# Transformer layer: normalised causal attention, then a rank-gated low-rank linear layer

A Trainium2 kernel in Tile, and a series of changes to it. Each change is traced through the code, then its result is given.

The `Order` object keeps a clock that each `mm` advances, and a heap of deferred steps that `pump` issues between matmuls; `in_order` then chains the instructions of every engine in that order. Each batch is normalised, split into fp16 high and low parts, transposed by SY, and multiplied on PE in three passes into the `mm` banks, while `softmax_block` and `av_block` use the `s` and `av` banks. `o_block` for a batch runs during the next batch, or inside pair 1 for the last one, and stores `x1`. `f_pair` then computes the second layer for two row tiles at a time with seven half-size block products, eight until `T4` is loaded, plus a gated low-rank term. A `tc.If` block repeats the whole computation without causal skipping when a row maximum is very low.

## The inputs

The reference program's inputs, by name, type and shape:

~~~text
L0_attn_x: float32 [8, 512, 1024]
L0_attn_w_qkv: float32 [1536, 1024]
L0_attn_b_qkv: float32 [1536]
L0_attn_w_o: float32 [1024, 512]
L0_attn_b_o: float32 [1024]
L0_ffn_W: float32 [1024, 1024]
L0_ffn_b: float32 [1024]
L0_ffn_A: float32 [64, 1024]
L0_ffn_B: float32 [1024, 64]
L0_ffn_gate_w: float32 [4, 1024]
L0_ffn_gate_b: float32 [4]
~~~

## The kernel

This version passes the check below.

~~~python
import heapq
from contextlib import ExitStack
import concourse.bass as bass
import concourse.tile as tile
from concourse import mybir, bass_isa
from concourse._compat import with_exitstack
F32 = mybir.dt.float32
F16 = mybir.dt.float16
BF16 = mybir.dt.bfloat16
I32 = mybir.dt.int32
AF = mybir.ActivationFunctionType
ALU = mybir.AluOpType
AX = mybir.AxisListType
PSUM = bass.MemoryType.PSUM
DRAM = bass.MemoryType.DRAM
EPS = 1e-5
BIG = 1e30
TINY = 2.0 ** -20
ONE = 2.0 ** 14
MASKED = -10000.0
LOW = 9800.0
PASSES = ((0, 0), (0, 1), (1, 0))
class Order:
    def __init__(self):
        self.now = 0.0
        self.heap = []
        self.n = 0
    def at(self, t, fn):
        self.n += 1
        heapq.heappush(self.heap, (t, self.n, fn))
    def after(self, d, fn):
        self.at(self.now + d, fn)
    def pump(self):
        while self.heap and self.heap[0][0] <= self.now:
            heapq.heappop(self.heap)[2]()
    def skip(self):
        t, _, fn = heapq.heappop(self.heap)
        self.now = max(self.now, t)
        fn()
    def drain(self):
        while self.heap:
            self.skip()
    def until(self, ready):
        while not ready():
            self.skip()
    def run(self, gen):
        self.pump()
        for _ in gen:
            self.pump()
@with_exitstack
def kernel_body(
    ctx: ExitStack,
    tc: tile.TileContext,
    x: bass.AP,
    wqkv: bass.AP,
    bqkv: bass.AP,
    wo: bass.AP,
    bo: bass.AP,
    wf: bass.AP,
    bf: bass.AP,
    ag: bass.AP,
    bl: bass.AP,
    gb: bass.AP,
    jinv: bass.AP,
    rinv: bass.AP,
    out: bass.AP,
):
    nc = tc.nc
    P = 128
    NB, S, D = x.shape
    NT = S // P
    KC = D // P
    NP = 4
    R = 64
    G = 4
    S_STEP, AV_LAG, K_LAG = 22, 72, 18
    F0 = max(1, min(2, NB - 6))
    cp = ctx.enter_context(tc.tile_pool(name="const", bufs=1))
    wp = ctx.enter_context(tc.tile_pool(name="wts", bufs=1))
    fp = ctx.enter_context(tc.tile_pool(name="f4", bufs=1))
    hp = ctx.enter_context(tc.tile_pool(name="half", bufs=1))
    sp = ctx.enter_context(tc.tile_pool(name="small", bufs=4))
    dp = ctx.enter_context(tc.tile_pool(name="dram", bufs=1, space=DRAM))
    pmm = ctx.enter_context(tc.tile_pool(name="pmm", bufs=3, space=PSUM))
    ps2 = ctx.enter_context(tc.tile_pool(name="ps2", bufs=2, space=PSUM))
    pav = ctx.enter_context(tc.tile_pool(name="pav", bufs=1, space=PSUM))
    V, A, G_, PE, SY = nc.vector, nc.scalar, nc.gpsimd, nc.tensor, nc.sync
    uid = [0]
    def T(pool, shape, dt, tag, bufs=None):
        uid[0] += 1
        kw = {} if bufs is None else {"bufs": bufs}
        return pool.tile(shape, dt, tag=tag, name=f"{tag}_{uid[0]}", **kw)
    cols = cp.tile([P, 192], F32, tag="cols", name="cols")
    ncol = [0]
    def C(shape, dt=F32, name=None):
        if len(shape) == 2 and shape[1] <= 12:
            ncol[0] += shape[1]
            assert ncol[0] <= 192
            return cols[:, ncol[0] - shape[1] : ncol[0]]
        return cp.tile(shape, dt, tag=name, name=name)
    def stage(shape, tag="f4"):
        return T(fp, shape, F32, tag, {"f4": 3, "a32": 2, "xr": 2}[tag])
    def small(w, tag):
        return T(sp, [P, w], F32, tag)
    first = len(nc.cur_bb.bb.instructions)
    def in_order(first):
        last = {}
        info = mybir.DependencyInfo(mybir.DependencyClass.NoSync, mybir.DependencyReason.DATA)
        for ins in nc.cur_bb.bb.instructions[first:]:
            if ins.engine in last:
                tc.add_manual_dep(ins, last[ins.engine], info, reason="order of the work")
            last[ins.engine] = ins.name
    o = Order()
    after = o.after
    mask = C([P, S], BF16, "mask")
    G_.memset(mask, 0.0)
    G_.affine_select(
        out=mask[:, S - P :], in_=mask[:, S - P :], pattern=[[-1, P]],
        compare_op=ALU.is_ge, fill=-BIG, base=0, channel_multiplier=1,
    )
    mhalf = C([P, 2])
    G_.memset(mhalf, -0.5)
    bq_raw = C([P, 12])
    bq_abs = C([P, 12])
    def pow2_reduce(m):
        r = C([P, m.shape[1]])
        G_.partition_all_reduce(r, m, P, bass_isa.ReduceOp.max)
        return r
    def pow2(r):
        n = r.shape[1]
        V.tensor_scalar(r, r, TINY, None, ALU.max)
        p, i = C([P, n]), C([P, n])
        V.tensor_scalar(p.bitcast(I32), r.bitcast(I32), 0x7F800000, None, ALU.bitwise_and)
        V.tensor_scalar(i.bitcast(I32), p.bitcast(I32), -1, 254 << 23, ALU.mult, ALU.add)
        return p, i
    def absmax(dst, src):
        V.tensor_reduce(dst, src, AX.X, ALU.max, apply_absolute_value=True)
    def split(dst_hi, dst_lo, src, scale, eng=V):
        A.activation(dst_hi, src, AF.Copy, scale=scale)
        after(8, lambda: low_part(dst_lo, src, scale, dst_hi, eng))
    def low_part(lo, src, scale, hi, eng):
        if eng is G_:
            A.activation(src, src, AF.Copy, scale=scale)
            G_.tensor_tensor(lo, src, hi, ALU.subtract)
        else:
            V.scalar_tensor_tensor(lo, src, scale, hi, ALU.mult, ALU.subtract)
    def times(dst, src, s1, s2=None):
        if s2 is None:
            V.tensor_scalar(dst, src, s1, None, ALU.mult)
        else:
            V.tensor_scalar(dst, src, s1, s2, ALU.mult, ALU.mult)
    def fetch(src, d, fn, tag="f4", shape=(P, D)):
        st = stage(list(shape), tag)
        SY.dma_start(out=st, in_=src)
        after(d, lambda: fn(st))
    w = {}
    def new_weights():
        w["A"] = T(wp, [P, 2, KC, S], F16, "wA")
        w["B"] = T(wp, [P, 2, 4, KC, P], F16, "wB")
    def new_wC():
        w["C"] = T(wp, [P, 2, 4, KC, P], F16, "wC")
    new_weights()
    def new_wO():
        w["O"] = T(wp, [P, 2, NP, D], F16, "wO")
    new_wO()
    bq = C([P, 8])
    esc = C([P, NP])
    nesc = C([P, NP])
    bv = C([P, NP])
    sc_qk = C([P, 8])
    sc_v = C([P, 1])
    m_v = C([P, 4])
    inv = {}
    def load_x(b, t, tag="f4"):
        xt = stage([P, D], tag)
        SY.dma_start(out=xt, in_=x[b, t * P : (t + 1) * P, :])
        return xt
    def load_chunk(c, tag="f4", eng=SY):
        st = stage([P, KC, P], tag)
        eng.dma_start(out=st, in_=wqkv[c])
        return st
    def chunk_max(dst, st, c):
        absmax(dst, st.rearrange("p a b -> p (a b)"))
        V.tensor_tensor(dst, dst, bq_abs[:, c : c + 1], ALU.max)
    def w_qk(c):
        pair, isk = c % 4, c // 4
        wt = w["B"] if pair < 2 else w["C"]
        n = (pair % 2) * 2 + isk
        return wt[:, 0, n], wt[:, 1, n], sc_qk[:, c : c + 1]
    def split_hi(c, st):
        hi, _, scale = w_qk(c)
        A.activation(hi, st, AF.Copy, scale=scale)
    def split_lo(c, st, eng=V):
        hi, lo, scale = w_qk(c)
        low_part(lo, st, scale, hi, eng)
    def split_qk(c, st, eng=V):
        split_hi(c, st)
        after(8, lambda: split_lo(c, st, eng))
    def split_v(j, st):
        js = slice(j * P, (j + 1) * P)
        split(w["A"][:, 0, :, js], w["A"][:, 1, :, js], st, sc_v, G_ if j == 1 else V)
    def scale_qk(pair, r):
        p, i = pow2(r)
        cs = slice(pair, 8, 4)
        times(sc_qk[:, cs], i, 4.0)
        V.scalar_tensor_tensor(bq[:, cs], bq_raw[:, cs], 8.0, i, ALU.mult, ALU.mult)
        ps = slice(pair, pair + 1)
        times(esc[:, ps], p[:, 0:1], p[:, 1:2], 1.0 / 64)
        times(nesc[:, ps], esc[:, ps], -1.0)
    def prep_qk(pair, sts=None, d=24):
        m = C([P, 2])
        if sts is None:
            sts = [load_chunk(c, "xr") for c in (pair, 4 + pair)]
        def reduce():
            r = pow2_reduce(m)
            after(6, lambda: scale(r))
        def scale(r):
            scale_qk(pair, r)
            if pair == 2:
                new_wC()
            split_qk(pair, sts[0])
            after(6, lambda: split_qk(4 + pair, sts[1], G_))
        for j in range(2):
            after(d + 6 * j, lambda j=j: chunk_max(m[:, j : j + 1], sts[j], pair + 4 * j))
        after(d + 12, reduce)
    def prep_v(sts):
        m = C([P, 1])
        V.tensor_reduce(m, m_v, AX.X, ALU.max)
        r = pow2_reduce(m)
        def scale():
            _, i = pow2(r)
            inv["v"] = i
            times(sc_v, i, 4.0)
            times(bv, bq_raw[:, 8:12], i, 8.0)
            for j in range(4):
                after(2 + 5 * j, lambda j=j: split_v(j, sts[j]))
        after(3, scale)
    bo_s = C([P, D], F32, "bo_s")
    eps_a = C([P, 1])
    sc_o = C([P, 1])
    def split_o(d, step):
        for j in range(4):
            after(d + step * j, lambda j=j: fetch(
                wo[j], 36, lambda st: split(
                    w["O"][:, 0, j, :], w["O"][:, 1, j, :], st, sc_o, G_ if j % 2 else V
                )
            ))
    def prep_o():
        m4 = C([P, 4])
        def reduce():
            m = C([P, 1])
            V.tensor_reduce(m, m4, AX.X, ALU.max)
            after(6, lambda: scale(pow2_reduce(m)))
        def scale(r):
            def go():
                _, i = pow2(r)
                times(sc_o, i, 2.0 ** 13)
                sa = C([P, 1])
                times(sa, sc_o, inv["v"], 8.0)
                times(eps_a, sa, sa, EPS)
                after(20, lambda: times(bo_s, bo_s, sa))
            after(6, go)
        for j in range(4):
            after(30 * j, lambda j=j: fetch(wo[j], 36, lambda st: absmax(m4[:, j : j + 1], st)))
        after(136, reduce)
        SY.dma_start(out=bo_s, in_=bo.partition_broadcast(P))
        split_o(150, 30)
    def rstd_of(var, eps, mul, n=1):
        v = small(n, "lnv")
        if isinstance(eps, float):
            G_.tensor_scalar(v, var, eps, None, ALU.add)
        else:
            G_.tensor_tensor(v, var, eps, ALU.add)
        y = small(n, "lny")
        G_.tensor_tensor(y, v, mhalf[:, :n], ALU.pow)
        t = small(n, "lnt")
        G_.tensor_tensor(t, y, y, ALU.mult)
        G_.tensor_tensor(t, t, v, ALU.mult)
        G_.tensor_scalar(t, t, -0.5 * mul, 1.5 * mul, ALU.mult, ALU.add)
        rstd = small(n, "rstd")
        G_.tensor_tensor(rstd, y, t, ALU.mult)
        return rstd
    def bn_half(st6, k, src):
        V.bn_stats(st6[:, k, :], src)
    def bn_mv(st6, mv=None):
        if mv is None:
            mv = small(2, "mv")
        V.bn_aggr(mv, st6)
        return mv
    def new_st6():
        return T(sp, [P, 2, 6], F32, "st6")
    def ln_stats(xt, mv=None):
        st6 = new_st6()
        for k in range(2):
            bn_half(st6, k, xt[:, k * S : (k + 1) * S])
        return bn_mv(st6, mv)
    def normalise(xt, mv, rstd):
        V.tensor_scalar(xt, xt, mv[:, 0:1], rstd, ALU.subtract, ALU.mult)
    def new_hl(xt):
        hl = T(hp, [P, 2, D], F16, "hl", 2)
        A.copy(hl[:, 0, :], xt)
        return hl
    def ln_low(eng, hl, xt):
        eng.tensor_tensor(hl[:, 1, :], xt, hl[:, 0, :], ALU.subtract)
    def ln_T(hl, XT, t):
        for s in range(2):
            SY.dma_start_transpose(out=XT[:, s, :, t * P : (t + 1) * P], in_=hl[:, s, :])
    def ln_chain(xt, XT, t, mul, done):
        def s1():
            mv = ln_stats(xt)
            after(6, lambda: s2(mv))
        def s2(mv):
            rstd = rstd_of(mv[:, 1:2], EPS, mul)
            after(14, lambda: s3(mv, rstd))
        def s3(mv, rstd):
            normalise(xt, mv, rstd)
            after(6, s4)
        def s4():
            hl = new_hl(xt)
            after(8, lambda: s5(hl))
        def s5(hl):
            ln_low(G_, hl, xt)
            after(14, lambda: (ln_T(hl, XT(), t), done()))
        after(24, s1)
    def new_XT():
        return T(hp, [P, 2, KC, S], F16, "XT", 2)
    x1 = [[T(dp, [P, D], F32, f"x1_{b}_{t}") for t in range(NT)] for b in range(NB)]
    nb_all = C([P, NB, NP, NT, 2], F32, "nb_all")
    def mm(ps, lhsT, rhs, start, stop, cost=None):
        PE.matmul(ps, lhsT=lhsT, rhs=rhs, start=start, stop=stop)
        o.now += ps.free_size() / 512 if cost is None else cost
    def mm3(ps, lhs, rhs, n):
        for j, (a, b) in enumerate(PASSES):
            for k in range(n):
                mm(ps, lhs(a, k), rhs(b, k), k == 0 and j == 0, k == n - 1 and j == 2)
                yield
    def v_block(st, t):
        XT = st["XT"]
        ps = T(pmm, [P, S], F32, "mm")
        yield from mm3(
            ps, lambda a, k: XT[:, a, k, t * P : (t + 1) * P], lambda b, k: w["A"][:, b, k, :], KC
        )
        def evac():
            vt = T(hp, [P, 2, S], F16, "v", 6)
            A.copy(vt[:, 0, :], ps)
            after(5, lambda: V.tensor_tensor(vt[:, 1, :], ps, vt[:, 0, :], ALU.subtract))
            after(10, lambda: st["v"].__setitem__(t, vt))
        after(1, evac)
    HALF = (slice(0, 64), slice(64, 128))
    def qk_chunk(st, c):
        pair, isk = c % 4, c // 4
        XT = st["XT"]
        wt = w["B"] if pair < 2 else w["C"]
        n = (pair % 2) * 2 + isk
        ps = T(pmm, [P, S], F32, "mm")
        for ts in (slice(0, S),) if st["n_ln"] else [slice(t * P, (t + 1) * P) for t in range(NT)]:
            yield from mm3(
                ps[:, ts], lambda a, k: wt[:, a, n, k, :], lambda b, k: XT[:, b, k, ts], KC
            )
        bc = bq[:, c : c + 1]
        def high():
            d = T(hp, [P, 2 + isk, S], F16, "k" if isk else "q", 3)
            for h, r in enumerate(HALF):
                A.activation(d[r, h, :], ps[r], AF.Identity, bias=bc[r])
            after(6, lambda: low(d))
        def low(d):
            if isk:
                for h, r in enumerate(HALF):
                    V.tensor_copy(d[HALF[1 - h], h, :], d[r, h, :])
            for h, r in enumerate(HALF):
                dst = d[r, 2, :] if isk else d[HALF[1 - h], h, :]
                V.scalar_tensor_tensor(dst, ps[r], bc[r], d[r, h, :], ALU.add, ALU.subtract)
            st["qk"][c] = d
            if isk:
                for i in range(NT):
                    t = max(o.now + K_LAG, st["s_time"][0] + S_STEP)
                    st["s_time"][0] = t
                    o.at(t, lambda i=i: softmax_block(st, pair, i))
        after(1, high)
    def softmax_block(st, pair, i):
        q, k, full = st["qk"][pair], st["qk"][4 + pair], st["full"]
        n = NT if full else i + 1
        L = n * P
        s = T(ps2, [P, 2, S], F32, "s")
        ts = slice(i * P, (i + 1) * P)
        for h in range(2):
            mm(s[:, h, :L], q[:, h, ts], k[:, h, :L], True, False)
        for h, r in enumerate(HALF):
            mm(s[:, h, :L], q[r, h, ts], k[r, 2, :L], False, True)
        rsum, rr = small(2, "rsum"), small(2, "rr")
        nb = st["nb"][:, pair, i, :]
        pe = []
        def s1():
            rmax = small(2, "rmax")
            for h in range(2):
                e = T(fp, [P, S], F32, "e", 4)
                if full:
                    keep, drop, fill = full
                    c0 = S - P - i * P
                    V.tensor_tensor(e, s[:, h, :], keep[:, c0 : c0 + S], ALU.mult)
                    V.scalar_tensor_tensor(
                        e, drop[:, c0 : c0 + S], fill[:, pair : pair + 1], e, ALU.mult, ALU.add
                    )
                    V.tensor_reduce(rmax[:, h : h + 1], e, AX.X, ALU.max)
                else:
                    V.tensor_tensor_reduce(
                        out=e[:, :L], in0=s[:, h, :L], in1=mask[:, S - L :], scale=1.0,
                        scalar=-3e38, op0=ALU.add, op1=ALU.max, accum_out=rmax[:, h : h + 1],
                    )
                pe.append(e)
            times(nb, rmax, nesc[:, pair : pair + 1])
            after(7, s2)
        def s2():
            for h in range(2):
                A.activation(
                    pe[h][:, :L], pe[h][:, :L], AF.Exp, bias=nb[:, h : h + 1],
                    scale=esc[:, pair : pair + 1], accum_out=rsum[:, h : h + 1],
                )
            after(10, s3)
        def s3():
            V.reciprocal(rr, rsum)
            times(rr, rr, 1024.0)
            after(3, s4)
        def s4():
            hl = T(hp, [P, NT, 2, 2, P], F16, "phl", 2)
            e3 = [e[:, :L].rearrange("p (j f) -> p j f", f=P) for e in pe]
            for h in range(2):
                A.activation(hl[:, :n, h, 0, :], e3[h], AF.Copy, scale=rr[:, h : h + 1])
            after(7, lambda: s5(hl, e3))
        def s5(hl, e3):
            for h in range(2):
                V.scalar_tensor_tensor(
                    hl[:, :n, h, 1, :], e3[h], rr[:, h : h + 1], hl[:, :n, h, 0, :],
                    ALU.mult, ALU.subtract,
                )
            after(6, lambda: s6(hl))
        def s6(hl):
            PT = T(hp, [P, NT, 2, 2, P], F16, "PT", 4)
            SY.dma_start_transpose(
                out=PT[:, :n].rearrange("p j h s t -> p (j h s) t"),
                in_=hl[:, :n].rearrange("p j h s f -> p (j h s f)"),
            )
            st["PT"][pair, i] = PT
        after(5, s1)
        st["todo"].append((pair, i))
        after(AV_LAG, lambda: av_next(st))
    def av_next(st):
        pair, i = st["todo"][0]
        n = NT if st["full"] else i + 1
        if (pair, i) not in st["PT"] or any(j not in st["v"] for j in range(n)):
            after(4, lambda: av_next(st))
            return
        st["todo"].pop(0)
        av_block(st, pair, i, n)
    def av_block(st, pair, i, n):
        if i == 0:
            st["av"] = T(pav, [P, S], F32, "av")
        av, PT = st["av"], st["PT"].pop((pair, i))
        for j in range(n):
            for m, (a, b) in enumerate(PASSES):
                for h, r in enumerate(HALF):
                    c0 = pair * P + h * 64
                    mm(
                        av[r, i * P : (i + 1) * P], st["v"][j][:, a, c0 : c0 + 64],
                        PT[:, j, h, b, :], j == 0 and m == 0, j == n - 1 and m == 2,
                        0.25 if h == 0 else 0.1,
                    )
        if i < NT - 1:
            return
        def s1():
            v32 = T(fp, [P, S], F32, "v32", 1)
            A.activation(v32, av, AF.Identity, bias=bv[:, pair : pair + 1], scale=2.0 ** -10)
            after(5, lambda: s2(v32))
        def s2(v32):
            VT = T(hp, [P, 2, S], F16, "VT", 6)
            V.tensor_copy(VT[:, 0, :], v32)
            after(4, lambda: s3(v32, VT))
        def s3(v32, VT):
            G_.tensor_tensor(VT[:, 1, :], v32, VT[:, 0, :], ALU.subtract)
            after(6, lambda: st["VT"].__setitem__(pair, VT))
        after(2, s1)
    def o_block(st, b, t):
        ts = slice(t * P, (t + 1) * P)
        st6 = new_st6()
        a = []
        def evac(ps, h):
            if h == 0:
                a.append(stage([P, D], "a32"))
            a32 = a[0]
            hs = slice(h * S, (h + 1) * S)
            V.tensor_tensor(a32[:, hs], ps, bo_s[:, hs], ALU.add)
            bn_half(st6, h, a32[:, hs])
            if h == 1:
                mv = bn_mv(st6)
                after(6, lambda: s2(mv))
        def s2(mv):
            rstd = rstd_of(mv[:, 1:2], eps_a, 1.0)
            after(14, lambda: s3(mv, rstd))
        def s3(mv, rstd):
            normalise(a[0], mv, rstd)
            after(6, s4)
        def s4():
            a32 = a[0]
            G_.tensor_tensor(a32, a32, xr, ALU.add)
            after(24, lambda: SY.dma_start(out=x1[b][t], in_=a32))
        for h in range(2):
            ps = T(pmm, [P, S], F32, "mm")
            yield from mm3(
                ps, lambda a, p: st["VT"][p][:, a, ts],
                lambda b_, p: w["O"][:, b_, p, h * S : (h + 1) * S], NP,
            )
            if h == 0:
                xr = load_x(b, t, "xr")
            after(2, lambda ps=ps, h=h: evac(ps, h))
    f = {}
    def load_f_consts():
        f["gb"] = C([P, 2, G], F32, "gb_f")
        for t in range(2):
            SY.dma_start(out=f["gb"][:, t, :], in_=gb.partition_broadcast(P))
        f["jinv"] = C([P, R], F32, "jinv_f")
        SY.dma_start(out=f["jinv"], in_=jinv.partition_broadcast(P))
        f["rinv"] = C([P, G])
        SY.dma_start(out=f["rinv"], in_=rinv.partition_broadcast(P))
    def scales_f():
        m8, mx = C([P, 8]), C([P, 5])
        def max_ag(st):
            for k, sl in enumerate((slice(0, R), slice(R, R + G))):
                V.tensor_reduce(
                    mx[:, 1 + k : 2 + k], st[:, :, sl], AX.XY, ALU.max, apply_absolute_value=True
                )
        for j in range(8):
            after(60 * j, lambda j=j: fetch(
                wf[j], 36, lambda st: absmax(m8[:, j : j + 1], st)
            ))
        after(480, lambda: fetch(ag, 36, max_ag, shape=(P, KC, R + G)))
        after(540, lambda: fetch(bl, 36, lambda st: absmax(mx[:, 3:4], st)))
        after(600, lambda: fetch(bf.partition_broadcast(P), 36, lambda st: absmax(mx[:, 4:5], st)))
        after(650, lambda: V.tensor_reduce(mx[:, 0:1], m8, AX.X, ALU.max))
        def reduce():
            r = pow2_reduce(mx)
            after(8, lambda: scale(r))
        def scale(r):
            p, i = pow2(r)
            sw, u = C([P, 1]), C([P, 1])
            times(sw, i[:, 0:1], 2.0 ** 12)
            times(u, i[:, 1:2], i[:, 3:4], 2.0 ** 13)
            V.tensor_tensor(sw, sw, u, ALU.min)
            times(u, i[:, 4:5], 2.0 ** 23)
            V.tensor_tensor(sw, sw, u, ALU.min)
            for name in ("a", "g", "gi", "b", "bias"):
                f[name] = C([P, 1])
            f["eps"] = C([P, 2])
            f["w"] = sw
            times(f["a"], i[:, 1:2], 2.0 ** 10)
            times(f["g"], i[:, 2:3], 2.0 ** 10)
            times(f["gi"], p[:, 2:3], 2.0 ** -15)
            times(f["b"], p[:, 1:2], sw, 2.0)
            times(f["bias"], sw, 2.0 ** -9)
            sf = C([P, 1])
            times(sf, sw, 32.0)
            for t in range(2):
                times(f["eps"][:, t : t + 1], sf, sf, EPS)
        after(670, reduce)
    def prep_fx():
        AG = C([P, 2, KC, R + G], F16, "AG")
        B1 = C([P, D], F16, "B1")
        B2 = C([P, D], F16, "B2")
        f.update(AG=AG, B1=B1, B2=B2)
        def do_ag(st):
            split(AG[:, 0, :, :R], AG[:, 1, :, :R], st[:, :, :R], f["a"])
            split(AG[:, 0, :, R:], AG[:, 1, :, R:], st[:, :, R:], f["g"])
        def do_b(st):
            A.activation(B1, st, AF.Copy, scale=f["b"])
            G_.memset(B2, 0.0)
            after(8, lambda: V.scalar_tensor_tensor(
                B2[:R], st[:R], f["b"][:R], B1[:R], ALU.mult, ALU.subtract
            ))
        def do_bias(st):
            bh = T(hp, [P, D], F16, "hl", 2)
            A.activation(B2[64:65, :], st[64:65, :], AF.Copy, scale=f["bias"][64:65])
            A.activation(bh[96:97, :], st[96:97, :], AF.Copy, scale=f["bias"][96:97])
            after(10, lambda: V.scalar_tensor_tensor(
                B2[96:97, :], st[96:97, :], f["bias"][96:97], bh[96:97, :],
                ALU.mult, ALU.subtract,
            ))
        def load_bias():
            st = stage([P, D])
            SY.dma_start(out=st[64:65, :], in_=bf)
            SY.dma_start(out=st[96:97, :], in_=bf)
            after(24, lambda: do_bias(st))
        fetch(ag, 36, do_ag, shape=(P, KC, R + G))
        after(40, lambda: fetch(bl, 36, do_b))
        after(80, load_bias)
    A11, A12, A21, A22, S1, S2, S3, S4 = range(8)
    B11, B12, B21, B22, T1, T2, T3, T4 = range(8)
    HC = KC // 2
    Q = S // 2
    wd = [T(dp, [P, 2, HC, S], F16, f"wd_{k}") for k in range(8)]
    def write_w(j, h):
        st, t = stage([P, 4, Q]), stage([P, 4, Q])
        hs = slice(h * Q, (h + 1) * Q)
        for i in range(2):
            SY.dma_start(
                out=st[:, 2 * i : 2 * i + 2],
                in_=wf[i * HC + j].rearrange("p (a c) -> p a c", a=2)[:, :, hs],
            )
        def sums():
            for n, x, y, op in (
                (0, st[:, 1], st[:, 0], ALU.subtract), (1, t[:, 0], st[:, 3], ALU.subtract),
                (2, st[:, 3], st[:, 1], ALU.subtract), (3, st[:, 2], t[:, 1], ALU.add),
            ):
                V.tensor_tensor(t[:, n], x, y, op)
            after(4, lambda: parts(st, 0, lambda: after(6, lambda: parts(t, 4, lambda: None))))
        def parts(src, k0, then):
            hl = T(hp, [P, 2, 4, Q], F16, "hl", 2)
            split(hl[:, 0], hl[:, 1], src, f["w"])
            def write():
                for k in range(4):
                    if k0 + k != B12:
                        SY.dma_start(out=wd[k0 + k][:, :, j, hs], in_=hl[:, :, k])
                then()
            after(18, write)
        after(36, sums)
    f["W"] = {}
    def load_w(tag, *ks):
        wt = T(wp, [P, 2, 2, HC, S], F16, tag)
        for n, k in enumerate(ks):
            SY.dma_start(out=wt[:, n], in_=wd[k])
            f["W"][k] = wt[:, n]
    sx = {}
    pairs = [(b, 2 * i) for b in range(NB) for i in range(2)]
    def new_pair(q):
        sx[q] = dict(XT=T(hp, [P, 2, 4 * KC, P], F16, "XT", 2))
    def x_prep(q):
        b, t = pairs[q]
        N0, N1, S12 = (
            T(hp, [P, D], F32, "PT", 4) if q % 2 and q > 1 else stage([P, D]) for _ in range(3)
        )
        N = (N0, N1)
        lo, hi = slice(0, S), slice(S, D)
        for i in range(2):
            SY.dma_start(out=N[i], in_=x1[b][t + i])
        def transpose(hl, n):
            for s in range(2):
                SY.dma_start_transpose(
                    out=sx[q]["XT"][:, s, n * KC : (n + 1) * KC, :], in_=hl[:, s, :]
                )
        def s1():
            mv = T(sp, [P, 2, 2], F32, "mv2")
            for i in range(2):
                ln_stats(N[i], mv[:, i, :])
            after(6, lambda: s2(mv))
        def s2(mv):
            r = rstd_of(mv[:, :, 1], EPS, 32.0, 2)
            after(14, lambda: s3(mv, r))
        def s3(mv, r):
            for i in range(2):
                normalise(N[i], mv[:, i, :], r[:, i : i + 1])
            after(5, s4)
        def s4():
            hl = [new_hl(N[i]) for i in range(2)]
            V.tensor_tensor(S12[:, lo], N[1][:, lo], N[1][:, hi], ALU.add)
            V.tensor_tensor(S12[:, hi], N[0][:, lo], S12[:, lo], ALU.subtract)
            after(8, lambda: s5(hl))
        def s5(hl):
            ln_low(G_, hl[0], N[0])
            ln_low(V, hl[1], N[1])
            after(12, lambda: s6(hl))
        def s6(hl):
            if q not in sx:
                after(2, lambda: s6(hl))
                return
            for i in (1, 0):
                transpose(hl[i], i)
            V.tensor_tensor(N[0][:, lo], N[0][:, lo], N[1][:, lo], ALU.subtract)
            V.tensor_tensor(N[0][:, hi], N[0][:, hi], S12[:, hi], ALU.add)
            h2 = new_hl(S12)
            after(6, lambda: s7(h2))
        def s7(h2):
            h3 = new_hl(N[0])
            ln_low(G_, h2, S12)
            after(12, lambda: s8(h2, h3))
        def s8(h2, h3):
            transpose(h2, 2)
            ln_low(G_, h3, N[0])
            after(14, lambda: (transpose(h3, 3), sx[q].__setitem__("ready", True)))
        after(30, s1)
    def route(st):
        XT = st["XT"]
        ps = T(pmm, [P, 2, R + G], F32, "mm")
        for t in range(2):
            yield from mm3(
                ps[:, t, :], lambda a, k: XT[:, a, t * KC + k, :], lambda b, k: f["AG"][:, b, k, :],
                KC,
            )
        def s1():
            xa = T(fp, [P, 2, R], F32, "v32", 1)
            g = T(sp, [P, 2, G], F32, "g")
            V.scalar_tensor_tensor(g, ps[:, :, R:], f["gi"], f["gb"], ALU.mult, ALU.add)
            mx = small(2, "gmx")
            V.tensor_reduce(mx, g, AX.X, ALU.max)
            V.tensor_tensor(g, g, mx.unsqueeze(2).to_broadcast([P, 2, G]), ALU.is_ge)
            V.tensor_tensor(g, g, f["rinv"].unsqueeze(1).to_broadcast([P, 2, G]), ALU.mult)
            iv = small(2, "giv")
            V.tensor_reduce(iv, g, AX.X, ALU.max)
            V.tensor_tensor(
                xa, f["jinv"].unsqueeze(1).to_broadcast([P, 2, R]),
                iv.unsqueeze(2).to_broadcast([P, 2, R]), ALU.is_gt,
            )
            V.scalar_tensor_tensor(xa, ps[:, :, :R], 2.0 ** -11, xa, ALU.mult, ALU.mult)
            xh = T(hp, [P, 2, 2, P], F16, "phl", 2)
            G_.memset(xh[:, 1, :, R:], 0.0)
            G_.memset(xh[:, 1, :, 64:65], ONE)
            G_.memset(xh[:, 1, :, 96:97], ONE)
            after(6, lambda: s2(xa, xh))
        def s2(xa, xh):
            for s in range(2):
                A.copy(xh[:, s, :, :R], xa)
            after(4, lambda: s3(xa, xh))
        def s3(xa, xh):
            V.tensor_tensor(xh[:, 0, :, R:], xa, xh[:, 0, :, :R], ALU.subtract)
            after(2, lambda: s4(xh))
        def s4(xh):
            XA = T(hp, [P, 2, 2, P], F16, "k", 3)
            SY.dma_start_transpose(
                out=XA.rearrange("p s t c -> p (s t) c"), in_=xh.rearrange("p s t c -> p (s t c)")
            )
            st["XA"] = XA
        after(2, s1)
    def f_pair(q, others=(None, None)):
        b, t = pairs[q]
        st = sx[q]
        XT = st["XT"]
        last = q == len(pairs) - 1
        yield from route(st)
        st6 = [new_st6() for _ in range(2)]
        y = {}
        def prod(ps, xi, wi, start, stop=True):
            w_ = f["W"][wi]
            for j, (pa, pb) in enumerate(PASSES):
                for k in range(HC):
                    mm(
                        ps, XT[:, pa, xi * HC + k, :], w_[:, pb, k, :],
                        start and j == 0 and k == 0, stop and j == 2 and k == HC - 1,
                    )
                    yield
        def lora(ps, i, h, start=False):
            o.until(lambda: "XA" in st)
            for s, bm in enumerate((f["B1"], f["B2"])):
                mm(ps, st["XA"][:, s, i, :], bm[:, h * S : (h + 1) * S], start and s == 0, s == 1)
                yield
        def bank():
            return T(pmm, [P, S], F32, "mm")
        def tile_(tag):
            return T(hp, [P, S], F32, tag, {"v": 6, "q": 3}[tag])
        def add(dst, x, z):
            V.tensor_tensor(dst, x, z, ALU.add)
        def finish(*rows):
            n = len(rows)
            mv = T(sp, [P, n, 2], F32, f"mvf{n}")
            for j, i in enumerate(rows):
                bn_mv(st6[i], mv[:, j, :])
            after(5, lambda: f1(rows, mv))
        def f1(rows, mv):
            n = len(rows)
            xr = []
            for j, i in enumerate(rows):
                xr.append(stage([P, D], "xr"))
                SY.dma_start(out=xr[j], in_=x1[b][t + i])
            rstd = rstd_of(mv[:, :, 1], f["eps"][:, :n], 1.0, n)
            after(10, lambda: f2(rows, mv, xr, rstd))
        def f2(rows, mv, xr, rstd):
            nmr = small(len(rows), "nmr")
            V.scalar_tensor_tensor(nmr, mv[:, :, 0], -1.0, rstd, ALU.mult, ALU.mult)
            after(2, lambda: f3(rows, xr, nmr, rstd))
        def f3(rows, xr, nmr, rstd):
            for j, i in enumerate(rows):
                for h in range(2):
                    r = y[i, h]
                    A.activation(
                        r, r, AF.Identity, bias=nmr[:, j : j + 1], scale=rstd[:, j : j + 1]
                    )
                    after(4 + 6 * (2 * j + h), lambda i=i, h=h, r=r, x=xr[j]: f4_(i, h, r, x))
        def f4_(i, h, r, xr):
            hs = slice(h * S, (h + 1) * S)
            eng = V if last and h == 0 else G_
            eng.tensor_tensor(r, r, xr[:, hs], ALU.add)
            rows = slice((t + i) * P, (t + i + 1) * P)
            after(10, lambda: SY.dma_start(out=out[b, rows, hs], in_=r))
        def u1(ps):
            y[0, 0] = tile_("v")
            A.copy(y[0, 0], ps)
        def u2(ps):
            y[1, 0] = tile_("v")
            add(y[1, 0], ps, y[0, 0])
        def u4(ps):
            y[0, 1] = tile_("q")
            add(y[0, 1], ps, y[1, 0])
        def u3(ps):
            y[1, 1] = tile_("q")
            add(y[1, 1], ps, y[0, 1])
            add(y[1, 0], ps, y[1, 0])
        def sum_(i, h, ps):
            add(y[i, h], ps, y[i, h])
            bn_half(st6[i], h, y[i, h])
        for xi, wi, then in ((A11, B11, u1), (S2, T2, u2), (S1, T1, u4)):
            ps = bank()
            yield from prod(ps, xi, wi, True)
            after(1, lambda then=then, ps=ps: then(ps))
        p7, l22 = (T(ps2, [P, 2, S], F32, "s")[:, 0, :] for _ in range(2))
        yield from prod(p7, S3, T3, True)
        after(1, lambda: u3(p7))
        if others[0]:
            yield from others[0]()
        c11 = bank()
        yield from prod(c11, A12, B21, True, False)
        yield from lora(c11, 0, 0)
        after(1, lambda: sum_(0, 0, c11))
        yield from lora(l22, 1, 1, True)
        after(1, lambda: sum_(1, 1, l22))
        c12 = bank()
        yield from prod(c12, S4, B22, True, False)
        yield from lora(c12, 0, 1)
        def row0():
            sum_(0, 1, c12)
            if last:
                finish(0)
        after(1, row0)
        if others[1]:
            yield from others[1]()
        c21 = bank()
        if T4 in f["W"]:
            yield from prod(c21, A22, T4, True, False)
        else:
            yield from prod(c21, A22, B21, True, False)
            yield from prod(c21, A22, T2, False, False)
        yield from lora(c21, 1, 0)
        def row1():
            sum_(1, 0, c21)
            finish(*((1,) if last else (0, 1)))
        after(1, row1)
    s_time = [-100.0]
    def new_a(b, full=None):
        return dict(
            XT=new_XT(), v={}, qk={}, PT={}, VT={}, todo=[], s_time=s_time, full=full, n_ln=0,
            nb=nb_all[:, b],
        )
    def count(st):
        st["n_ln"] = st.get("n_ln", 0) + 1
    def ln1(st, b, t):
        ln_chain(load_x(b, t), lambda: st["XT"], t, 2.0, lambda: count(st))
    sa = {}
    sa[0] = new_a(0)
    SY.dma_start(out=bq_raw, in_=bqkv)
    xs = [load_x(0, t) for t in range(2)]
    cq = [load_chunk(0, "a32"), load_chunk(4, "a32")]
    xs += [load_x(0, 2), load_x(0, 3, "xr")]
    vst = T(wp, [P, 4, KC, P], F32, "wC")
    for j, c in enumerate((1, 5)):
        SY.dma_start(out=vst[:, j], in_=wqkv[c])
    XT = sa[0]["XT"]
    rs = [None] * NT
    def stats(t):
        mv = T(sp, [P, 2, 2], F32, "mv2")
        for j in range(2):
            ln_stats(xs[t + j], mv[:, j, :])
        r = rstd_of(mv[:, :, 1], EPS, 2.0, 2)
        rs[t : t + 2] = [(mv[:, j, :], r[:, j : j + 1]) for j in range(2)]
    def norm(t):
        normalise(xs[t], *rs[t])
    stats(0)
    times(bq_abs, bq_raw, -(2.0 ** -10))
    V.scalar_tensor_tensor(bq_abs, bq_raw, 2.0 ** -10, bq_abs, ALU.mult, ALU.max)
    m = C([P, 2])
    for j in range(2):
        chunk_max(m[:, j : j + 1], cq[j], 4 * j)
    r0 = pow2_reduce(m)
    norm(0)
    norm(1)
    hl = [new_hl(xs[t]) for t in range(2)]
    ln_low(G_, hl[0], xs[0])
    ln_T(hl[0], XT, 0)
    stats(2)
    scale_qk(0, r0)
    split_hi(0, cq[0])
    ln_low(V, hl[1], xs[1])
    ln_T(hl[1], XT, 1)
    norm(2)
    norm(3)
    hl = [new_hl(xs[2])]
    A.dma_start(out=vst[:, 2], in_=wqkv[8])
    hl.append(new_hl(xs[3]))
    ln_low(G_, hl[0], xs[2])
    ln_T(hl[0], XT, 2)
    split_lo(0, cq[0], V)
    ln_low(V, hl[1], xs[3])
    ln_T(hl[1], XT, 3)
    split_hi(4, cq[1])
    split_lo(4, cq[1], V)
    SY.dma_start(out=vst[:, 3], in_=wqkv[9])
    vw = [vst[:, 2], vst[:, 3], load_chunk(10, "xr"), load_chunk(11)]
    prep_qk(1, [vst[:, 0], vst[:, 1]], 0)
    for j in range(4):
        after(16 + 5 * j, lambda j=j: chunk_max(m_v[:, j : j + 1], vw[j], 8 + j))
    after(38, lambda: prep_v(vw))
    for n, d in ((2, 90), (3, 156)):
        after(d, lambda n=n: prep_qk(n))
    for b in range(NB):
        st = sa[b]
        o.until(lambda: b == 0 or st["n_ln"] == NT)
        if b + 1 < NB:
            def start(b=b):
                sa[b + 1] = new_a(b + 1)
            after(20, start)
            for t in range(NT):
                after((21 + 100 * t) if b else (60 + 66 * t), lambda b=b, t=t: ln1(sa[b + 1], b + 1, t))
        else:
            after(20, lambda: new_pair(0))
            after(40, lambda: x_prep(0))
        if b == 0:
            after(330, prep_o)
        if b == 1:
            after(255, load_f_consts)
        if b == F0:
            after(60, scales_f)
        if b == F0 + 1:
            after(300, prep_fx)
        if b == F0 + 2:
            for n in range(2 * HC):
                after(60 + 150 * n, lambda n=n: write_w(n // 2, n % 2))
        def qk(*ps):
            for p in ps:
                o.run(qk_chunk(st, p))
        def vv(*ts):
            for t in ts:
                o.run(v_block(st, t))
        def oo(*ts):
            for t in ts:
                if b > 0:
                    pv = sa[b - 1]
                    o.until(lambda: len(pv["VT"]) == NP)
                    o.run(o_block(pv, b - 1, t))
        qk(0, 4)
        if b == 0:
            qk(1, 5)
            vv(0, 1)
        else:
            vv(0, 1)
            qk(1, 5)
        vv(2, 3)
        if b == NB - 1:
            load_w("wA", T2, B11)
            load_w("wB", T1, B21)
        qk(2, 6)
        oo(0, 1)
        if b == NB - 1:
            x_prep(1)
        qk(3, 7)
        if b == NB - 1:
            load_w("wC", T3, B22)
            new_pair(1)
        oo(2, 3)
    pv = sa[NB - 1]
    def rows_low():
        low = C([P, 1])
        V.tensor_reduce(low, nb_all.rearrange("p b c i h -> p (b c i h)"), AX.X, ALU.max)
        lows = pow2_reduce(low)
        flag = C([P, 1]).bitcast(I32)
        V.tensor_scalar(flag, lows, LOW, None, ALU.is_ge)
        after(40, lambda: f.__setitem__(
            "again", nc.values_load(flag[0:1, 0:1], min_val=0, max_val=1)
        ))
    def last_o(*ts):
        o.until(lambda: len(pv["VT"]) == NP)
        for t in ts:
            yield from o_block(pv, NB - 1, t)
    for q in range(len(pairs)):
        o.until(lambda: "ready" in sx[q])
        if q > 0 and q + 1 < len(pairs):
            new_pair(q + 1)
        if q == 2:
            load_w("wO", T4)
        if q == len(pairs) - 3:
            after(20, rows_low)
        if q + 2 < len(pairs):
            after(69, lambda: x_prep(q + 2))
        o.run(f_pair(q, (lambda: last_o(0, 1), lambda: last_o(2, 3)) if q == 1 else (None, None)))
    o.drain()
    in_order(first)
    with tc.If(f["again"] > 0):
        first = len(nc.cur_bb.bb.instructions)
        fill = C([P, NP])
        V.tensor_scalar(fill.bitcast(I32), esc.bitcast(I32), -1, 254 << 23, ALU.mult, ALU.add)
        times(fill, fill, MASKED)
        new_weights()
        new_wC()
        for c in range(8):
            split_qk(c, load_chunk(c))
            o.drain()
        for j in range(4):
            split_v(j, load_chunk(8 + j))
            o.drain()
        new_wO()
        split_o(0, 50)
        o.drain()
        for b in range(NB):
            st = new_a(b)
            for t in range(NT):
                ln1(st, b, t)
                o.drain()
            for t in range(NT):
                o.run(v_block(st, t))
                o.drain()
            keep, drop = stage([P, D], "xr"), stage([P, D], "xr")
            G_.memset(keep, 1.0)
            G_.affine_select(
                out=keep, in_=keep, pattern=[[-1, D]],
                compare_op=ALU.is_ge, fill=0.0, base=S - P, channel_multiplier=1,
            )
            V.tensor_scalar(drop, keep, -1.0, 1.0, ALU.mult, ALU.add)
            st["full"] = (keep, drop, fill)
            for p in range(NP):
                o.run(qk_chunk(st, p))
                o.run(qk_chunk(st, 4 + p))
                o.drain()
            for t in range(NT):
                o.run(o_block(st, b, t))
                o.drain()
        load_w("wA", T2, B11)
        load_w("wB", T1, B21)
        load_w("wC", T3, B22)
        load_w("wO", T4)
        for q in range(len(pairs)):
            new_pair(q)
            x_prep(q)
            o.drain()
            o.run(f_pair(q))
            o.drain()
        in_order(first)
def kernel(
    L0_attn_x, L0_attn_w_qkv, L0_attn_b_qkv, L0_attn_w_o, L0_attn_b_o, L0_ffn_W, L0_ffn_b,
    L0_ffn_A, L0_ffn_B, L0_ffn_gate_w, L0_ffn_gate_b,
):
    import numpy as _np
    import concourse.bacc as _bacc
    import concourse.tile as _tile
    from concourse import mybir as _mybir
    from concourse.bass_utils import run_bass_kernel_spmd as _run
    c = _np.ascontiguousarray
    x = c(L0_attn_x)
    nb, s, d = x.shape
    f32 = x.dtype
    lay = {
        "x": x,
        "wqkv": c(L0_attn_w_qkv.reshape(12, 128, 8, 128).transpose(0, 3, 2, 1)),
        "bqkv": c(L0_attn_b_qkv.reshape(12, 128).transpose(1, 0)),
        "wo": c(L0_attn_w_o.transpose(1, 0).reshape(4, 128, d)),
        "bo": c(L0_attn_b_o.reshape(1, d)),
        "wf": c(L0_ffn_W.transpose(1, 0).reshape(8, 128, d)),
        "bf": c(L0_ffn_b.reshape(1, d)),
        "ag": c(
            _np.concatenate([L0_ffn_A, L0_ffn_gate_w], 0).reshape(68, 8, 128).transpose(2, 1, 0)
        ),
        "bl": c(_np.concatenate([L0_ffn_B.transpose(1, 0)] * 2, 0)),
        "gb": c(L0_ffn_gate_b.reshape(1, 4)),
        "jinv": (1.0 / (_np.arange(64) + 0.5)).astype(f32).reshape(1, 64),
        "rinv": (1.0 / _np.array([8, 16, 32, 64])).astype(f32).reshape(1, 4),
    }
    nc = _bacc.Bacc("TRN2", target_bir_lowering=False, num_devices=1, dynamic_dma_scratch_size=1024)
    arrays, args = {}, []
    for name, a in lay.items():
        arrays[f"in_{name}_dram"] = a
        args.append(
            nc.dram_tensor(
                f"in_{name}_dram", a.shape, _mybir.dt.from_np(a.dtype), kind="ExternalInput"
            ).ap()
        )
    args.append(
        nc.dram_tensor("out_0_dram", (nb, s, d), _mybir.dt.from_np(f32), kind="ExternalOutput").ap()
    )
    with _tile.TileContext(nc) as tc:
        kernel_body(tc, *args)
    r = _run(nc, [arrays], core_ids=[0])
    return r.results[0]["out_0_dram"]
~~~

## The check

Each version is built for the chip and then run in the instruction-level simulator with its race detector on. The run must end, and the outputs must be finite and agree with the reference within bounds. A version can fail by a data race (a PSUM bank conflict among them), a semaphore race, a deadlock, NaN or inf, wrong values, a read of memory that it has not written, or a refusal by the build. The simulator fills memory that was never written with NaN and refuses most reads of bytes that still belong to an earlier tile. Tile gives a tile its slot at its first write; tiles of one tag take their slots in the order in which the code first writes them, while other ready work may be reordered; a deadlock over slots is found when the kernel is built.

## Change 1, to the kernel above

~~~diff
--- before.py
+++ after.py
@@ -1000,9 +1000,6 @@
         for j in range(4):
             split_v(j, load_chunk(8 + j))
             o.drain()
-        new_wO()
-        split_o(0, 50)
-        o.drain()
         for b in range(NB):
             st = new_a(b)
             for t in range(NT):
~~~

The change removes `new_wO()`, `split_o(0, 50)` and their `o.drain()` from the `tc.If` block, so the second run no longer allocates and fills a tile for `w["O"]`. Two things are to be checked: whether the tile that `w["O"]` names still owns its bytes and holds the output weights when the second run's `o_block` reads it, and whether the block's own `load_w("wO", T4)` gets the `wO` slot.

`w["O"]` names the tile from the first `new_wO()`, filled by `split_o(150, 30)`. A tile keeps its slot at least until its last reader, and that reader is now `o_block` inside `tc.If`, so the weights are intact there. The block's own `load_w("wO", T4)` follows those reads in code.

The main loop makes an earlier claim: `if q == 2:` also calls `load_w("wO", T4)`. Tag `wO` has one slot, owned by a tile whose last reads lie in a block that follows the whole main loop. The load on SY cannot be placed.

`in_order` chains later SY work behind it. `new_pair(3)` is called just before the load, so `s6` of `x_prep(3)` issues its transposes after it. They are the last readers of both `hl` slots, so `new_hl(S12)` waits on A. The copy in `u1` stands behind it, the banks of `u1`, `u2` and `u4` fill all three `mm` slots, and `c11` waits. The main loop needs the second run to finish and the second run needs the main loop: a deadlock at build.

Verdict: it deadlocks.

Result: the version deadlocked.

~~~text
DeadlockException: Deadlock detected!
Tile hl_2109_12121 (needed by I-12122, InstTensorCopy from kernel.py::301) is waiting for a slot of tag 'hl' of pool 'half' (bufs=2); all of that tag's slots are held by hl_2082_11945, hl_2083_11947.
Tile wO_2106_12089 (needed by I-12090, InstDMACopy from kernel.py::628) is waiting for a slot of tag 'wO' of pool 'wts' (bufs=1); all of that tag's slots are held by wO_3_90.
Tile mm_2134_12273 (needed by I-12274, InstMatmult from kernel.py::330) is waiting for a slot of tag 'mm' of pool 'pmm' (bufs=3); all of that tag's slots are held by mm_2118_12171, mm_2126_12211, mm_2129_12234.
If the tiles on a line above must be live at the same time, raise bufs= for their tag or give some of them another tag.
  line 1078, in kernel: with _tile.TileContext(nc) as tc:
~~~

## Change 2, to the kernel above

~~~diff
--- before.py
+++ after.py
@@ -633,10 +633,8 @@
         sx[q] = dict(XT=T(hp, [P, 2, 4 * KC, P], F16, "XT", 2))
     def x_prep(q):
         b, t = pairs[q]
-        N0, N1, S12 = (
-            T(hp, [P, D], F32, "PT", 4) if q % 2 and q > 1 else stage([P, D]) for _ in range(3)
-        )
-        N = (N0, N1)
+        N = [T(hp, [P, D], F32, "PT", 4) if q % 2 else stage([P, D]) for _ in range(2)]
+        S12 = T(hp, [P, D], F32, "PT", 4) if q % 2 else stage([P, D])
         lo, hi = slice(0, S), slice(S, D)
         for i in range(2):
             SY.dma_start(out=N[i], in_=x1[b][t + i])
@@ -733,6 +731,8 @@
         XT = st["XT"]
         last = q == len(pairs) - 1
         yield from route(st)
+        bc = T(ps2, [P, 2, S], F32, "s")
+        bb, c = bc[:, 0, :], bc[:, 1, :]
         st6 = [new_st6() for _ in range(2)]
         y = {}
         def prod(ps, xi, wi, start, stop=True):
~~~

The change makes `x_prep` take `N` and `S12` from tag `PT` for every odd `q`, now including 1, and adds a tile `bc` to `f_pair`. Two things are to be checked: whether `x_prep(1)` and the last batch's `softmax_block` calls can share the four `PT` slots without waiting on each other, and whether `bc` leaves `p7` and `l22` the `s` slots they need.

Tag `PT` has four slots. A softmax tile is first written 38 units after its block's matmuls (5+7+10+3+7+6) and is read by `av_block` at `AV_LAG`, 72. Blocks are scheduled at least 22 units apart, so at most two such tiles are live, and with `N[0]` and `N[1]` they make four.

`S12` is first written 55 units into `x_prep`. If it comes fifth, it waits for the older softmax tile, already 22 units into its 34, so its `av_block` is within 12 units on PE. Once `S12` holds a slot, the next softmax transpose likewise waits for the one remaining softmax tile, again 12 units from its reads. Twelve units are at most twelve full-width matmuls, no more than the shortest bank, on `XT` or `VT` data filled earlier. A softmax block among them takes the `s` slot of two blocks before, which V has read by then. They need neither the waiting V write nor the waiting SY transpose, so each wait ends.

`bc` is created, but no instruction writes `bb` or `c`. A slot is given at the first write, so `bc` takes none. `p7` and `l22` remain the only `s` tiles that `f_pair` writes.

Verdict: it passes the check.

Result: the version passed the check.

## Change 3, to the kernel above

~~~diff
--- before.py
+++ after.py
@@ -749,8 +749,10 @@
             for s, bm in enumerate((f["B1"], f["B2"])):
                 mm(ps, st["XA"][:, s, i, :], bm[:, h * S : (h + 1) * S], start and s == 0, s == 1)
                 yield
-        def bank():
-            return T(pmm, [P, S], F32, "mm")
+        def bank(kind="mm"):
+            if kind == "s":
+                return T(ps2, [P, 2, S], F32, "s")[:, 0, :]
+            return T(pmm, [P, S], F32, "mm") if kind == "mm" else T(pav, [P, S], F32, "av")
         def tile_(tag):
             return T(hp, [P, S], F32, tag, {"v": 6, "q": 3}[tag])
         def add(dst, x, z):
@@ -803,16 +805,15 @@
         def sum_(i, h, ps):
             add(y[i, h], ps, y[i, h])
             bn_half(st6[i], h, y[i, h])
-        for xi, wi, then in ((A11, B11, u1), (S2, T2, u2), (S1, T1, u4)):
-            ps = bank()
+        for xi, wi, then, kind in (
+            (A11, B11, u1, "s"), (S2, T2, u2, "mm"), (S1, T1, u4, "s"), (S3, T3, u3, "mm")
+        ):
+            ps = bank(kind)
             yield from prod(ps, xi, wi, True)
             after(1, lambda then=then, ps=ps: then(ps))
-        p7, l22 = (T(ps2, [P, 2, S], F32, "s")[:, 0, :] for _ in range(2))
-        yield from prod(p7, S3, T3, True)
-        after(1, lambda: u3(p7))
         if others[0]:
             yield from others[0]()
-        c11 = bank()
+        c11, l22 = bank("av" if q else "mm"), bank("s")
         yield from prod(c11, A12, B21, True, False)
         yield from lora(c11, 0, 0)
         after(1, lambda: sum_(0, 0, c11))
~~~

The change lets `bank` choose among `pmm`, `ps2` and `pav`, alternates the first four products between `s` and `mm`, and puts `c11` in `av` for nonzero `q`. Two things are to be checked: whether the `av` slot is free of attention work whenever `c11` is first written, and whether the two `s` slots serve the products, `l22` and the remaining `softmax_block` calls without a circular wait.

`c11` takes `av` only for nonzero `q`. In `f_pair(1)` it is created after `others[0]()`, where `last_o` runs `o.until(lambda: len(pv["VT"]) == NP)`. A `VT` entry is set after the A activation that reads that pair's `av`, so the matmuls and reads of all four pairs stand ahead of `c11`. In later pairs the previous holder is the earlier `c11`, read by `sum_` one unit after its last matmul. Pair 0, which runs beside pending `av_block` calls, uses `mm`. The second run drains before each pair.

On `s`, PE writes the A11·B11 bank, the S1·T1 bank, then `l22`. The 12 matmuls of S2·T2 separate the first two, and S3·T3 with `c11` puts 26 before `l22`. `u1` and `u4` read their banks one unit after the last matmul, so each read is issued before the pair's next `s` bank is written. A softmax tile is read by V five units after its matmuls, and blocks are 22 apart. One product and one softmax tile are live together, which two slots hold, and each reader needs only matmuls already issued.

Verdict: it passes the check.

Result: the version passed the check.

## Change 4, on top of change 3

~~~diff
--- before.py
+++ after.py
@@ -813,7 +813,7 @@
             after(1, lambda then=then, ps=ps: then(ps))
         if others[0]:
             yield from others[0]()
-        c11, l22 = bank("av" if q else "mm"), bank("s")
+        c11, l22 = bank("av"), bank("s")
         yield from prod(c11, A12, B21, True, False)
         yield from lora(c11, 0, 0)
         after(1, lambda: sum_(0, 0, c11))
@@ -829,7 +829,7 @@
         after(1, row0)
         if others[1]:
             yield from others[1]()
-        c21 = bank()
+        c21 = bank("s")
         if T4 in f["W"]:
             yield from prod(c21, A22, T4, True, False)
         else:
~~~

The change allocates `c11` from `av` for every `q`, the first pair included, and moves `c21` from `mm` to `s`. Two things are to be checked: whether `c11` of pair 0 can get the single `av` slot in PE order beside the last batch's pending `av_block` calls, and whether an `s` slot is released by earlier users before `c21` is first written.

In the last batch, take the end of chunk 7 as time 0. `low` runs at 7, `K_LAG` adds 18, and `S_STEP` puts pair 3's softmax blocks at 25, 47, 69 and 91. `AV_LAG`, counted after each block's matmuls (1, 2, 3 and 4 units), puts its `av_block` calls at 98, 121, 144 and 167. PE meanwhile runs two `o_block` calls (48), `route` (48 matmuls of 68 columns, about 6), four products (48) and the softmax matmuls (1+2+3+4), which is 112. The `av_block` matmuls mixed in add under 14. So pair 0 first writes `c11` between 112 and 126.

The single `av` slot was taken at 98 by pair 3's tile. Its release needs the A activation in `s1`, issued only after the block with `i == NT - 1`, at 167. `in_order` puts those matmuls behind `c11`'s first matmul on PE. `c11` waits for the `av` slot, the slot waits for the remaining `av_block` matmuls, and they wait behind `c11`.

`c21` on `s` is sound: `sum_(1, 1, l22)` reads `l22` one unit after its matmuls, and `c12` supplies 14 more before `c21`. PE never gets there, because the build deadlocks at `c11`.

Verdict: it deadlocks.

Result: the version deadlocked.

~~~text
DeadlockException: Deadlock detected!
Tile av_2001_11459 (needed by I-11461, InstMatmult from kernel.py::330) is waiting for a slot of tag 'av' of pool 'pav' (bufs=1); all of that tag's slots are held by av_1991_11391.
If the tiles on a line above must be live at the same time, raise bufs= for their tag or give some of them another tag.
  line 1082, in kernel: with _tile.TileContext(nc) as tc:
~~~

## Change 5, to the kernel above

~~~diff
--- before.py
+++ after.py
@@ -749,8 +749,10 @@
             for s, bm in enumerate((f["B1"], f["B2"])):
                 mm(ps, st["XA"][:, s, i, :], bm[:, h * S : (h + 1) * S], start and s == 0, s == 1)
                 yield
-        def bank():
-            return T(pmm, [P, S], F32, "mm")
+        def bank(kind="mm"):
+            if kind == "s":
+                return T(ps2, [P, 2, S], F32, "s")[:, 0, :]
+            return T(pmm, [P, S], F32, "mm") if kind == "mm" else T(pav, [P, S], F32, "av")
         def tile_(tag):
             return T(hp, [P, S], F32, tag, {"v": 6, "q": 3}[tag])
         def add(dst, x, z):
@@ -828,7 +830,7 @@
         after(1, row0)
         if others[1]:
             yield from others[1]()
-        c21 = bank()
+        c21 = bank("s")
         if T4 in f["W"]:
             yield from prod(c21, A22, T4, True, False)
         else:
~~~

The change gives `bank` a `kind` argument, defaulting to `mm`, and allocates `c21` from the `s` tag of `ps2` instead of `pmm`. Two things are to be checked: whether the two `s` slots serve `p7`, `l22`, `c21` and the next pair's `p7` in their order of first write, and whether `c21`'s products and `lora` form one accumulation group in its bank under either branch on `T4`.

PE first writes the `s` tiles of a pair in the order `p7`, `l22`, `c21`. V reads `p7` in `u3`, issued one unit after its 12 matmuls; `c11`, `l22` and `c12` then run before `c21`, which takes that slot. `sum_(1, 1, l22)` is issued one unit after `l22`'s two matmuls, so the next pair's `p7`, three products after its `route`, takes that slot. `row1` reads `c21` one unit after its last matmul, well before the next `l22`. None of these reads needs a matmul queued behind a waiting tile. The last batch's softmax blocks hold an `s` tile only until V reads it five units later.

`bank("s")` returns `[:, 0, :]`, 512 fp32 columns, one 2 KiB bank. With `T4`, `prod` starts once and `lora` adds two: 14 matmuls, one start. Without it, the second `prod` has `start` False: 26 matmuls, one start. The Trainium skill's PSUM page says a matmul without `first_mm` adds where the written-bit is set. Nothing else starts in that bank, so either branch is one sum.

Verdict: it passes the check.

Result: the version passed the check.

## Change 6, to the kernel above

~~~diff
--- before.py
+++ after.py
@@ -758,15 +758,14 @@
         def finish(*rows):
             n = len(rows)
             mv = T(sp, [P, n, 2], F32, f"mvf{n}")
+            xr = []
             for j, i in enumerate(rows):
                 bn_mv(st6[i], mv[:, j, :])
-            after(5, lambda: f1(rows, mv))
-        def f1(rows, mv):
-            n = len(rows)
-            xr = []
-            for j, i in enumerate(rows):
                 xr.append(stage([P, D], "xr"))
                 SY.dma_start(out=xr[j], in_=x1[b][t + i])
+            after(5, lambda: f1(rows, mv, xr))
+        def f1(rows, mv, xr):
+            n = len(rows)
             rstd = rstd_of(mv[:, :, 1], f["eps"][:, :n], 1.0, n)
             after(10, lambda: f2(rows, mv, xr, rstd))
         def f2(rows, mv, xr, rstd):
~~~

The change moves the allocation of the `xr` tiles and their loads from `x1` out of `f1` into `finish`, five units of `Order` time earlier. Two things are to be checked: whether the earlier holders of the two `xr` slots, including `o_block`, can release them without needing work queued behind these loads, and whether each `xr[j]` still carries the right row of `x1` through to `f4_`.

Tag `xr` has two slots. After `finish`, a pair's last read of `xr` is issued 5+10+2+22 = 39 units later, while the next pair has more than 84 matmuls before its own `finish`, so those slots are free. The last pair calls `finish(0)` and `finish(1)`, one slot each.

The tight case is pair 1, where `last_o(2, 3)` ends just before `c21`. The last `o_block` reads its `xr` on G_ in `s4`, 2+6+14+6 = 28 units after its last matmul. `T4` is not yet loaded, so `c21` takes 24+2 matmuls and `finish` comes at 27. The second load therefore waits on SY for a read issued one unit later. That read needs its own `xr` load, earlier on SY, and V's `normalise`, issued at 22; neither stands behind the new loads. The wait ends.

`xr` is now filled in the loop over `rows` in `finish`, one append per row from `x1[b][t + i]`. It passes through `f1` and `f2` to `f3`, which enumerates the same `rows` and binds `x=xr[j]`. Row and tile still match.

Verdict: it passes the check.

Result: the version passed the check.

## Change 7, to the kernel above

~~~diff
--- before.py
+++ after.py
@@ -160,9 +160,7 @@
     def new_wC():
         w["C"] = T(wp, [P, 2, 4, KC, P], F16, "wC")
     new_weights()
-    def new_wO():
-        w["O"] = T(wp, [P, 2, NP, D], F16, "wO")
-    new_wO()
+    w["O"] = T(wp, [P, 2, NP, D], F16, "wO")
     bq = C([P, 8])
     esc = C([P, NP])
     nesc = C([P, NP])
@@ -238,13 +236,6 @@
     bo_s = C([P, D], F32, "bo_s")
     eps_a = C([P, 1])
     sc_o = C([P, 1])
-    def split_o(d, step):
-        for j in range(4):
-            after(d + step * j, lambda j=j: fetch(
-                wo[j], 36, lambda st: split(
-                    w["O"][:, 0, j, :], w["O"][:, 1, j, :], st, sc_o, G_ if j % 2 else V
-                )
-            ))
     def prep_o():
         m4 = C([P, 4])
         def reduce():
@@ -264,7 +255,12 @@
             after(30 * j, lambda j=j: fetch(wo[j], 36, lambda st: absmax(m4[:, j : j + 1], st)))
         after(136, reduce)
         SY.dma_start(out=bo_s, in_=bo.partition_broadcast(P))
-        split_o(150, 30)
+        for j in range(4):
+            after(150 + 30 * j, lambda j=j: fetch(
+                wo[j], 36, lambda st: split(
+                    w["O"][:, 0, j, :], w["O"][:, 1, j, :], st, sc_o, G_ if j % 2 else V
+                )
+            ))
     def rstd_of(var, eps, mul, n=1):
         v = small(n, "lnv")
         if isinstance(eps, float):
@@ -733,6 +729,8 @@
         XT = st["XT"]
         last = q == len(pairs) - 1
         yield from route(st)
+        bc = T(ps2, [P, 2, S], F32, "s")
+        bb, c = bc[:, 0, :], bc[:, 1, :]
         st6 = [new_st6() for _ in range(2)]
         y = {}
         def prod(ps, xi, wi, start, stop=True):
@@ -749,10 +747,10 @@
             for s, bm in enumerate((f["B1"], f["B2"])):
                 mm(ps, st["XA"][:, s, i, :], bm[:, h * S : (h + 1) * S], start and s == 0, s == 1)
                 yield
-        def bank():
-            return T(pmm, [P, S], F32, "mm")
-        def tile_(tag):
-            return T(hp, [P, S], F32, tag, {"v": 6, "q": 3}[tag])
+        def u_tile():
+            return T(hp, [P, S], F32, "v", 6)
+        def y_tile():
+            return T(hp, [P, S], F32, "q", 3)
         def add(dst, x, z):
             V.tensor_tensor(dst, x, z, ALU.add)
         def finish(*rows):
@@ -776,9 +774,9 @@
         def f3(rows, xr, nmr, rstd):
             for j, i in enumerate(rows):
                 for h in range(2):
-                    r = y[i, h]
+                    r = u_tile()
                     A.activation(
-                        r, r, AF.Identity, bias=nmr[:, j : j + 1], scale=rstd[:, j : j + 1]
+                        r, y[i, h], AF.Identity, bias=nmr[:, j : j + 1], scale=rstd[:, j : j + 1]
                     )
                     after(4 + 6 * (2 * j + h), lambda i=i, h=h, r=r, x=xr[j]: f4_(i, h, r, x))
         def f4_(i, h, r, xr):
@@ -787,58 +785,59 @@
             eng.tensor_tensor(r, r, xr[:, hs], ALU.add)
             rows = slice((t + i) * P, (t + i + 1) * P)
             after(10, lambda: SY.dma_start(out=out[b, rows, hs], in_=r))
-        def u1(ps):
-            y[0, 0] = tile_("v")
-            A.copy(y[0, 0], ps)
-        def u2(ps):
-            y[1, 0] = tile_("v")
-            add(y[1, 0], ps, y[0, 0])
-        def u4(ps):
-            y[0, 1] = tile_("q")
-            add(y[0, 1], ps, y[1, 0])
-        def u3(ps):
-            y[1, 1] = tile_("q")
-            add(y[1, 1], ps, y[0, 1])
-            add(y[1, 0], ps, y[1, 0])
-        def sum_(i, h, ps):
-            add(y[i, h], ps, y[i, h])
-            bn_half(st6[i], h, y[i, h])
-        for xi, wi, then in ((A11, B11, u1), (S2, T2, u2), (S1, T1, u4)):
-            ps = bank()
-            yield from prod(ps, xi, wi, True)
-            after(1, lambda then=then, ps=ps: then(ps))
-        p7, l22 = (T(ps2, [P, 2, S], F32, "s")[:, 0, :] for _ in range(2))
-        yield from prod(p7, S3, T3, True)
-        after(1, lambda: u3(p7))
+        yield from prod(bb, S2, T2, True)
+        def first():
+            y["u4"] = u_tile()
+            A.copy(y["u4"], bb)
+        after(1, first)
+        a = T(pmm, [P, S], F32, "mm")
+        yield from prod(a, A11, B11, True)
+        def second():
+            y["u2"] = u_tile()
+            add(y["u2"], a, y["u4"])
+        after(1, second)
+        yield from prod(c, S1, T1, True)
+        after(1, lambda: add(y["u4"], c, y["u2"]))
+        yield from prod(bb, S3, T3, True)
         if others[0]:
             yield from others[0]()
-        c11 = bank()
-        yield from prod(c11, A12, B21, True, False)
-        yield from lora(c11, 0, 0)
-        after(1, lambda: sum_(0, 0, c11))
-        yield from lora(l22, 1, 1, True)
-        after(1, lambda: sum_(1, 1, l22))
-        c12 = bank()
-        yield from prod(c12, S4, B22, True, False)
-        yield from lora(c12, 0, 1)
-        def row0():
-            sum_(0, 1, c12)
+        d = T(pmm, [P, S], F32, "mm")
+        yield from lora(d, 1, 1, True)
+        def c22():
+            add(y["u4"], d, y["u4"])
+            y[1, 1] = y_tile()
+            add(y[1, 1], bb, y["u4"])
+            bn_half(st6[1], 1, y[1, 1])
+        after(1, c22)
+        yield from prod(a, A12, B21, False, False)
+        yield from lora(a, 0, 0)
+        def c11():
+            y[0, 0] = a
+            bn_half(st6[0], 0, a)
+        after(1, c11)
+        yield from prod(c, S4, B22, False, False)
+        yield from lora(c, 0, 1)
+        def c12():
+            y[0, 1] = y_tile()
+            add(y[0, 1], c, y["u2"])
+            bn_half(st6[0], 1, y[0, 1])
             if last:
                 finish(0)
-        after(1, row0)
+        after(1, c12)
         if others[1]:
             yield from others[1]()
-        c21 = bank()
         if T4 in f["W"]:
-            yield from prod(c21, A22, T4, True, False)
+            yield from prod(bb, A22, T4, False, False)
         else:
-            yield from prod(c21, A22, B21, True, False)
-            yield from prod(c21, A22, T2, False, False)
-        yield from lora(c21, 1, 0)
-        def row1():
-            sum_(1, 0, c21)
+            yield from prod(bb, A22, B21, False, False)
+            yield from prod(bb, A22, T2, False, False)
+        yield from lora(bb, 1, 0)
+        def c21():
+            y[1, 0] = y_tile()
+            add(y[1, 0], bb, y["u2"])
+            bn_half(st6[1], 0, y[1, 0])
             finish(*((1,) if last else (0, 1)))
-        after(1, row1)
+        after(1, c21)
     s_time = [-100.0]
     def new_a(b, full=None):
         return dict(
@@ -1000,9 +999,6 @@
         for j in range(4):
             split_v(j, load_chunk(8 + j))
             o.drain()
-        new_wO()
-        split_o(0, 50)
-        o.drain()
         for b in range(NB):
             st = new_a(b)
             for t in range(NT):
~~~

The change rewrites `f_pair` to accumulate later products onto earlier ones in `a`, `bb` and `c`, and drops `new_wO()` and `split_o` from the second run. Two things are to be checked: whether each bank still holds the intended partial sum when a `start=False` product adds to it, and whether `w["O"]` still owns its bytes and holds the output weights when the second run's `o_block` reads it.

`bb` and `c` are the halves of one `[P, 2, S]` fp32 tile, one 2 KiB bank each; `a` and `d` have their own. `a` starts with A11·B11 and later adds A12·B21; `c` starts with S1·T1 and adds S4·B22 after V has read it; `bb` restarts with S3·T3 after `first` copied it, then adds the A22 product. By the Trainium skill's PSUM page, written-bits stay set until a later `first_mm` in that bank, so on the chip each sum is the intended one.

`w["O"]` is bound once. The second run's `o_block` reads it, so it still owns the only `wO` slot inside `tc.If`, with its weights intact. But the main loop calls `load_w("wO", T4)` at `q == 2`, and that load on SY waits for this slot.

`in_order` holds later SY work behind it, including the transposes in `s6` of `x_prep(3)`, issued after `new_pair(3)` and the load. They are the last readers of both `hl` slots, so `new_hl(S12)` stalls A. The main loop needs a release that only the block after it can give: a deadlock at build.

Verdict: it deadlocks.

Result: the version deadlocked.

~~~text
DeadlockException: Deadlock detected!
Tile hl_2105_12113 (needed by I-12114, InstTensorCopy from kernel.py::297) is waiting for a slot of tag 'hl' of pool 'half' (bufs=2); all of that tag's slots are held by hl_2077_11936, hl_2078_11938.
Tile wO_2101_12080 (needed by I-12081, InstDMACopy from kernel.py::624) is waiting for a slot of tag 'wO' of pool 'wts' (bufs=1); all of that tag's slots are held by wO_3_90.
If the tiles on a line above must be live at the same time, raise bufs= for their tag or give some of them another tag.
  line 1077, in kernel: with _tile.TileContext(nc) as tc:
~~~
